# A change to a kernel

A Trainium2 kernel in raw Bass. Each change is traced through the code before it is run; then its result is given, and at the end why.

## The inputs

From the reference program:

~~~python
kernel_name = 'mk_decoder_postln_d1_seqx_r8_ff77a2'
~~~

The reference program's inputs, by name, type and shape:

~~~text
x: float32 [128, 64, 128]
ctx_1024: float32 [128, 64, 128]
L0_attn_W_in: float32 [384, 128]
L0_attn_W_out: float32 [128, 128]
L0_attn_ln_g: float32 [128]
L0_attn_ln_b: float32 [128]
L0_xattn_ln1_g: float32 [128]
L0_xattn_ln1_b: float32 [128]
L0_xattn_ln2_g: float32 [128]
L0_xattn_ln2_b: float32 [128]
L0_xattn_Wq: float32 [128, 1024]
L0_xattn_Wkv: float32 [128, 2048]
L0_xattn_Wo: float32 [1024, 128]
L0_ffn_W1: float32 [8, 128, 512]
L0_ffn_b1: float32 [8, 512]
L0_ffn_W2: float32 [8, 512, 128]
L0_ffn_b2: float32 [8, 128]
L0_ffn_Wg: float32 [128, 8]
L0_ffn_bg: float32 [8]
~~~

## The kernel

This version passes the check below. Parts that the changes do not touch are left out, as marked.

~~~python
import concourse.bass as bass
from concourse import mybir
from contextlib import ExitStack
FFN_ROWS = 256
def ffn_tiles(tokens, experts):
    most = (2 * tokens + experts * (FFN_ROWS - 1)) // FFN_ROWS
    return -(-most // 8) * 8
def decoder_layer(nc, x, ctx_in, w_in, w_out, ln_g, ln_b, ln1_g, ln1_b, ln2_g, ln2_b,
                  w_q, w_kv, w_o, expert_w, w_g, b_g, rot_cos, rot_sin, batch_of, eye,
                  before, expert_ids, region_base, row_ids, tile_ids, x_rows, y_rows, out):
    F32 = mybir.dt.float32
    BF16 = mybir.dt.bfloat16
    I32 = mybir.dt.int32
# ... lines 14 to 16 left out
    AX = mybir.AxisListType
    B, S, D = x.shape
    P = 128
    BT = P // S
    NT = B // BT
# ... lines 22 to 28 left out
    HI_BITS = -(1 << 12)
    F32R = mybir.dt.float32r
    EPS_LN, EPS_L2 = 1e-5, 1e-6
    N = B * S
    E = w_g.shape[1]
# ... lines 34 to 40 left out
    ROW = D + 2
    RING, W_RING = 4, 8
    ZT = 4
# ... lines 44 to 50 stand in the diff
        def sb(name, shape, dt=F32):
            return ctx.enter_context(nc.sbuf_tensor(name, shape, dt))
# ... lines 53 to 56 left out
        ident = sb("ident", [P, P])
        cosb = sb("cosb", [P, ROT])
        sinb = sb("sinb", [P, ROT])
        member = sb("member", [P, BT])
# ... lines 61 to 70 stand in the diff
        score_lo = sb("score_lo", [P, H, D], F32R)
        value_w = sb("value_w", [P, H, D])
# ... lines 73 to 81 left out
        x_raw = sb("x_raw", [P, 2, D])
        c_raw = sb("c_raw", [P, 2, D])
        st_in = sb("st_in", [P, 2, 2, 6])
        mv_in = sb("mv_in", [P, 2, 2, 2])
        ve_in = sb("ve_in", [P, 2, 2])
        rs_in = sb("rs_in", [P, 2, 2])
        x_hat = sb("x_hat", [P, 2, D])
        c_hat = sb("c_hat", [P, 2, D])
# ... lines 90 to 94 left out
        rs_qk = sb("rs_qk", [P, 2, 2])
        turned = sb("turned", [P, 2, 2, ROT])
# ... lines 97 to 121 stand in the diff
        tT = sb("tT", [P, 2, H, P])
        z2 = sb("z2", [P, 2, D])
        st_z2 = sb("st_z2", [P, 2, 6])
        mv_z2 = sb("mv_z2", [P, 2, 2])
        ve_z2 = sb("ve_z2", [P, 2, 1])
        rs_z2 = sb("rs_z2", [P, 2, 1])
        neg_max = sb("neg_max", [P, 2, UP])
        probs = sb("probs", [P, 2, UP, P])
        sums = sb("sums", [P, 2, UP])
# ... lines 131 to 137 stand in the diff
        tri = sb("tri", [P, P])
# ... lines 139 to 142 left out
        rbase = sb("rbase", [P, E])
# ... lines 144 to 159 stand in the diff
        seen = sb("seen", [P, 2, E], BF16)
# ... lines 161 to 163 left out
        pos_i = sb("pos_i", [P, 2, 2], I32)
        routed = sb("routed", [P, 2, 2, ROW])
        pad_row = sb("pad_row", [P, ROW])
        rows = sb("rows", [P, NT, D])
# ... lines 168 to 204 left out
        e_rs = sb("e_rs", [P, RING, ZT])
# ... lines 206 to 211 stand in the diff
        ps_u = pb("ps_u")
        ps_o = pb("ps_o")
        ps_a = pb("ps_a")
        ps_b = pb("ps_b")
# ... lines 216 to 218 left out
        A_AT = ps_a[:, P:P + BT]
        A_O = ps_a[:, 256:384]
# ... lines 221 to 226 stand in the diff
        KVT = ps_u[:, 0:BT * P]
        s_const = sem("s_const")
        s_gains = sem("s_gains")
# ... lines 230 to 234 left out
        half_set = sem("half_set")
        win_kept = sem("win_kept")
        prep_ps = sem("prep_ps")
        prep_act = sem("prep_act")
        prep_dve = sem("prep_dve")
# ... lines 240 to 260 stand in the diff
        s_out = [sem("s_out0"), sem("s_out1")]
# ... lines 262 to 267 left out
        def count(n):
            return max(n, 0) if isinstance(n, int) else n
        def settle(eng):
            eng.nop(nofuse=True)
# ... lines 272 to 287 left out
        def on(t, lag):
            return not isinstance(t, int) or 0 <= t + lag < NT
# ... lines 290 to 293 left out
        def one(t):
            return bass.ds(t, 1)
# ... lines 296 to 306 left out
        BANKS = len(banks)
        def products(k):
            return range(TURNED + 2 * k, TURNED + 2 * k + 2)
        def prep_kept(at):
            return (prep_act, prep_dve)[at % 2], at // 2 + 1
# ... lines 312 to 314 left out
        def _(sp):
            def load(j, q):
# ... lines 317 to 326 stand in the diff
            load(0, 0)
# ... lines 328 to 384 left out
        def half_count(t, p, lag, per):
            if isinstance(t, int):
                return per * ((t + lag) // 2 + 1)
            return (t + (lag - (p + lag) % 2 + 2)) * (per // 2)
        @block.gpsimd
        def _(pool):
# ... lines 391 to 398 stand in the diff
                pool.wait_ge(moments, n_moments)
                nc.gpsimd.tensor_tensor(ve, var, eps[:, 0:var.shape[-1]], ALU.add).then_inc(eps_done, 1)
                pool.wait_ge(eps_done, j + 1)
                nc.gpsimd.tensor_tensor(rs, ve, m_half[:, 0:rs.shape[-1]], ALU.pow).then_inc(rstd_done, 1)
            def scale(t, k):
                n, sl = t * 4 + k, k % 2
                pool.wait_ge(inv_done, n + 1)
# ... lines 406 to 420 left out
            def period(t, c):
                p, up = c % 2, t + 2
                p3, p2 = (p + 3) % 2, p
                for k in range(UNITS):
                    if k == 0 and on(t, -2):
                        rstd(mv_z2[:, p, 1:2], ve_z2[:, p], rs_z2[:, p], eps_ln, z2_moments, t - 1, z2_eps, z2_rstd, t - 2)
                    if on(t, 0):
                        scale(t, k)
# ... lines 429 to 454 stand in the diff
            def ffn(i, q):
                pool.wait_ge(f_y_done, TB * (i + 1))
                settle(pool)
                pool.wait_ge(f_id_done, i + 1)
                for b in range(TB):
                    settle(pool)
# ... lines 461 to 475 left out
        def _(act):
# ... lines 477 to 483 left out
            def keep_prepared(at):
                kind, _, dst = jobs[at]
                bank = banks[at % BANKS]
# ... lines 487 to 493 stand in the diff
                    nc.scalar.activation(dst, bank[:].rearrange("p (c d) -> p c d", c=4), ACT.Copy,
                                         scale=QS_SCALE if kind == "m" else 1.0).then_inc(prep_act, 1)
            for at in range(0, TURNED, 2):
# ... lines 497 to 502 stand in the diff
                act.wait_ge(p_done, count(n - 1))
                for j in range(UP):
                    last = nc.scalar.activation(probs[:, sl, j], ps_s[sl][:, j * P:(j + 1) * P], ACT.Exp,
                                                bias=neg_max[:, sl, j:j + 1], accum_out=sums[:, sl, j:j + 1])
                last.then_inc(exp_done, 1)
            def keep_t(t, k, p):
                n = t * 4 + (k - 2)
                kk = (k - 2) % 4
                pp = p if k > 1 else (p + 1) % 2
# ... lines 512 to 515 left out
            def period(t, c):
                p, up = c % 2, t + 2
                p3, p2, p1 = (p + 3) % 2, p, (p + 1) % 2
                for k in range(UNITS):
                    if isinstance(t, int) and t == FIRST:
# ... lines 521 to 523 left out
                    if on(t, 0):
# ... lines 525 to 534 stand in the diff
                        for j in range(2):
                            nc.scalar.activation(sq_junk[:, j], A_QKV[:, j * D:(j + 1) * D], ACT.Square,
                                                 accum_out=ss_qk[:, p3, j:j + 1]).then_inc(sq_done, 1)
                    if pair_on(t, p):
                        h = 8 * p + 2 * k
                        act.wait_ge(u_ps, 4 * t + (9 + k))
# ... lines 541 to 549 stand in the diff
                    if k and unit_on(t, k - 2):
                        keep_t(t, k, p)
                    if k == 1 and on(up, 3):
                        act.wait_ge(xT_ps, up + 4)
                        nc.scalar.activation(xnT[:, p3], A_XT, ACT.Identity, scale=gcol[:, 0:1],
# ... lines 555 to 562 stand in the diff
            for e in range(E // 2, E):
                at = act.value_load(pad_i[0:1, e:e + 1], min_val=0, max_val=E * CAP - T)
                act.dma_start(x_rows[bass.ds(at, T), :].rearrange("(b p) d -> p b d", p=P),
                              pad_row[:].rearrange("p (o d) -> p o d", o=1).to_broadcast([P, TB, ROW])).then_inc(pad_filled, 16)
            def upper_weights(i, q):
                act.wait_ge(f_w_upper_done, i + 1)
                nc.scalar.activation(f_w1_hi[:, q % 2], f_w_upper[:, q % 2], ACT.Copy).then_inc(f_w1_hi_done, 1)
# ... lines 570 to 593 left out
        def _(dve):
# ... lines 595 to 599 left out
            def keep_prepared(at):
                kind, _, dst = jobs[at]
                bank = banks[at % BANKS]
                dve.wait_ge(prep_ps, at + 1)
                if kind == "t":
                    nc.vector.tensor_copy(dst, bank[:]).then_inc(prep_dve, 1)
                else:
                    nc.vector.tensor_scalar(dst, bank[:].rearrange("p (c d) -> p c d", c=4),
                                            QS_SCALE if kind == "m" else 1.0, None, ALU.mult).then_inc(prep_dve, 1)
            for at in range(1, TURNED, 2):
# ... lines 610 to 615 stand in the diff
                dve.wait_ge(prep_dve, len(jobs) // 2)
                upper = t_flat.rearrange("p (n d) -> p n d", d=D)[:, 0:H]
                nc.vector.tensor_scalar(upper.bitcast(I32), score_w.bitcast(I32), HI_BITS, None,
                                        ALU.bitwise_and).then_inc(upper_done, 1)
                dve.wait_ge(upper_done, 1)
                nc.vector.tensor_copy(score_hi[:], upper).then_inc(score_split, 1)
                nc.vector.tensor_tensor(score_lo[:], score_w, upper, ALU.subtract).then_inc(score_split, 1)
            def period(t, c):
# ... lines 624 to 631 left out
                def inverse_sum(k):
                    n, sl = t * 4 + k, k % 2
                    dve.wait_ge(exp_done, n + 1)
                    nc.vector.reciprocal(inv_sum[:, sl], sums[:, sl]).then_inc(inv_done, 1)
                def keep_pT(k):
                    m, ss = t * 4 + (k - 1), (k - 1) % 2
                    dve.wait_ge(pT_ps, m + 1)
                    dve.wait_ge(t_ps, count(m - 1))
                    nc.vector.tensor_copy(pT[:, ss], ps_pT[:]).then_inc(pT_done, 1)
                def in_sums():
# ... lines 642 to 648 stand in the diff
                    dve.wait_ge(in_stats, 2 * up + (7 + j))
                    settle(dve)
                    nc.vector.bn_aggr(mv_in[:, p3, j], st_in[:, p3, j]).then_inc(in_moments, 1)
                def in_hats():
# ... lines 653 to 660 stand in the diff
                    trn = turned[:, p3].rearrange("p w (i two) -> p w i two", two=2)
                    sn = sinb[:].rearrange("p (o i two) -> p o i two", o=1, two=2)
                    dve.wait_ge(qkv_done, up + 4)
                    for j in range(2):
                        nc.vector.tensor_tensor(trn[:, :, :, j], pairs[:, :, :, 1 - j],
                                                sn[:, :, :, j].to_broadcast([P, 2, ROT // 2]), ALU.mult).then_inc(rot_turned, 1)
# ... lines 667 to 676 left out
                def kv_product():
                    dve.wait_ge(rot_done, up + 4)
                    nc.vector.tensor_tensor(kv_prod[:, p3], qkv[:, p3, D:2 * D], qkv[:, p3, 2 * D:3 * D],
                                            ALU.mult).then_inc(kvp_done, 1)
                def scale_queries():
                    dve.wait_ge(at_ps, up + 4)
                    for b in range(BT):
# ... lines 684 to 691 stand in the diff
                    nc.vector.bn_stats(st_z1[:, p2], z1[:, p2]).then_inc(z1_stats, 1)
                def z1_mean():
                    dve.wait_ge(z1_stats, up + 3)
                    settle(dve)
# ... lines 696 to 739 stand in the diff
                    nc.vector.bn_stats(st_z2[:, p], z2[:, p]).then_inc(z2_stats, 1)
                def z2_mean():
                    dve.wait_ge(z2_stats, t - 1)
                    settle(dve)
# ... lines 744 to 788 stand in the diff
                def seen_add():
                    dve.wait_ge(mask_done, t - 3)
                    dve.wait_ge(rank_ps, t - 4)
                    nc.vector.tensor_tensor(seen[:, 1 - p], seen[:, p], mask[:, p], ALU.add).then_inc(seen_done, 1)
# ... lines 793 to 799 stand in the diff
                    nc.vector.tensor_copy(routed[:, p, :, 0:D],
                                          rows[:, one(t - 4), :].to_broadcast([P, 2, D])).then_inc(rows_kept, 1)
                    nc.vector.tensor_copy(routed[:, p, :, D + 1:D + 2].bitcast(I32).rearrange("p s o -> p o s"),
                                          rids[:, one(t - 4), :]).then_inc(rids_kept, 1)
                def place_all():
                    dve.wait_ge(rank_ps, t - 3)
                    nc.vector.tensor_tensor(pos_all[:, p], B_RANK, rbase[:], ALU.add).then_inc(pos_all_done, 1)
# ... lines 807 to 847 left out
                if isinstance(t, int) and t == FIRST:
# ... lines 849 to 852 left out
                    gate_logits()
# ... lines 854 to 870 stand in the diff
                    split_scores()
# ... lines 872 to 898 stand in the diff
                    gate_ids()
# ... lines 900 to 1008 left out
        def _(pe):
            pe.wait_ge(s_ident, 16)
            pe.wait_ge(s_win, 32)
            def prepare(at):
# ... lines 1013 to 1026 left out
                for c in range(4):
# ... lines 1028 to 1035 left out
                    else:
                        last = nc.tensor.matmul(o, wvT[e, h // 2], wo_raw[e, h // 2], start=True, stop=True)
# ... lines 1038 to 1042 left out
            pe.wait_ge(s_gains, 16 * N_GAINS)
            def score(t, k, c):
                p = c % 2
# ... lines 1046 to 1057 stand in the diff
                    pe.wait_ge(t_done, 4 * t - 1)
                    pe.wait_ge(z2_done, t - 1)
# ... lines 1060 to 1062 left out
                for h in range(lo, hi):
                    last = nc.tensor.matmul(ps_o[:, 0:D], tT[:, (p + 1) % 2, h], value_w[:, h],
# ... lines 1065 to 1067 left out
            def turn_probs(t, k):
                m, ss = t * 4 + (k - 1), (k - 1) % 2
                pe.wait_ge(p_done, m + 1)
                pe.wait_ge(pT_done, m)
                for j in range(UP):
                    last = nc.tensor.transpose(ps_pT[:, j * P:(j + 1) * P], probs_n[:, ss, j], ident[:])
                last.then_inc(pT_ps, 1)
# ... lines 1075 to 1089 stand in the diff
                l_lo = lT_lo[:, pair].rearrange("p l s -> p (l s)")
                for j in range(2):
# ... lines 1092 to 1095 left out
                    last = nc.tensor.matmul(u, score_lo[:, h], l_hi, start=False, stop=True)
                last.then_inc(u_ps, 1)
            def period(t, c):
# ... lines 1099 to 1103 left out
                for k in range(UNITS):
# ... lines 1105 to 1120 left out
                    if k == 0 and on(up, 2):
                        pe.wait_ge(yT_done, 2 * up + 6)
                        nc.tensor.matmul(A_O, yT[:, p2], woutT[:], start=True, stop=True).then_inc(wo_ps, 1)
                    if k == 0 and on(t, -3):
                        pe.wait_ge(x2T_done, t - 2)
                        nc.tensor.matmul(B_GATE, x2T[:, p3], wg_sb[:], start=True, stop=True).then_inc(gate_ps, 1)
# ... lines 1127 to 1139 stand in the diff
                    if k:
                        if k != 2 and pair_on(t, p):
                            latents_part(t, k, c)
                        if unit_on(t, k - 2):
# ... lines 1144 to 1156 stand in the diff
                        pe.wait_ge(pick_done, up + 4)
                        nc.tensor.transpose(A_QT, qkv[:, p3, 0:D], ident[:])
                        nc.tensor.matmul(A_AT, kv_prod[:, p3], k_pick[:, p3], start=True, stop=True).then_inc(at_ps, 1)
            periods(pe, period)
            pe.wait_ge(pos_all_done, NT)
            pe.wait_ge(seen_done, NT + 1)
            nc.tensor.matmul(B_RANK, ones[:], seen[:, NT % 2], start=True, stop=True).then_inc(cnt_ps, 1)
# ... lines 1164 to 1237 left out
    ], axis=2)
# ... lines 1239 to 1262 left out
~~~

## The check

Each version is built for the chip and then run in the instruction-level simulator with its race detector on. The run must end, and the outputs must be finite and agree with the reference within bounds. A version can fail by a data race, a semaphore race, a deadlock, NaN or inf, wrong values, a read of memory that it has not written, or a refusal by the build. The simulator fills memory that was never written with NaN and refuses most reads of bytes that still belong to an earlier tile.

## Change 1, to the kernel above

~~~diff
--- before.py
+++ after.py
@@ -44,7 +44,7 @@
     NZ = NT // ZT
     QS_SCALE = 1.0 / HD ** 0.5
     x_t = x.rearrange("(t b) s d -> t (b s) d", b=BT)
-    ctx_t = ctx_in.rearrange("(t b) s d -> t b s d", b=BT)
+    ctx_t = ctx_in.rearrange("(t b) s d -> t (b s) d", b=BT)
     out_z = out.rearrange("(t b) s d -> t (b s) d", b=BT)
     ctx = ExitStack()
     with ctx:
@@ -61,10 +61,10 @@
         m_half = sb("m_half", [P, ZT])
         gcol = sb("gcol", [P, 1])
         bcol = sb("bcol", [P, 1])
-        g_ctx = sb("g_ctx", [P, D])
-        b_ctx = sb("b_ctx", [P, D])
-        g_lat = sb("g_lat", [P, D])
-        b_lat = sb("b_lat", [P, D])
+        g_ctx = sb("g_ctx", [P, 1])
+        b_ctx = sb("b_ctx", [P, 1])
+        g_lat = sb("g_lat", [P, 1])
+        b_lat = sb("b_lat", [P, 1])
         winT = sb("winT", [P, 3 * D])
         woutT = sb("woutT", [P, D])
         score_hi = sb("score_hi", [P, H, D], F32R)
@@ -97,25 +97,15 @@
         kv_prod = sb("kv_prod", [P, 2, D])
         k_pick = sb("k_pick", [P, 2, BT])
         yT = sb("yT", [P, 2, P])
-        attn_o = sb("attn_o", [P, 2, D])
         z1 = sb("z1", [P, 2, D])
-        x1s = sb("x1s", [P, 2, D])
         st_z1 = sb("st_z1", [P, 2, 6])
         mv_z1 = sb("mv_z1", [P, 2, 2])
-        ve_z1 = sb("ve_z1", [P, 2, 1])
-        rs_z1 = sb("rs_z1", [P, 2, 1])
-        st_x1 = sb("st_x1", [P, 2, 6])
-        mv_x1 = sb("mv_x1", [P, 2, 2])
-        ve_x1 = sb("ve_x1", [P, 2, 1])
-        rs_x1 = sb("rs_x1", [P, 2, 1])
+        ve_z1 = sb("ve_z1", [P, 2, 2])
+        rs_z1 = sb("rs_z1", [P, 2, 2])
         l_hat = sb("l_hat", [P, 2, D])
-        l_scaled = sb("l_scaled", [P, 2, D])
-        c_scaled = sb("c_scaled", [P, 2, D])
-        l_rows = sb("l_rows", [P, 4, D])
-        c_rows = sb("c_rows", [P, 4, D])
-        kv_rows = sb("kv_rows", [P, 2, BT, D])
+        KV_RING = 4
+        kv_rows = sb("kv_rows", [P, KV_RING, BT, D])
         kvT = sb("kvT", [P, 4, 4, S])
-        l_upper = sb("l_upper", [P, 2, P])
         lT_hi = sb("lT_hi", [P, 2, 2, P], F32R)
         lT_lo = sb("lT_lo", [P, 2, 2, P], F32R)
         u_sb = sb("u_sb", [P, 2, 2 * BT, H, S])
@@ -131,7 +121,6 @@
         inv_sum = sb("inv_sum", [P, 2, UP])
         probs_n = sb("probs_n", [P, 2, UP, P])
         pT = sb("pT", [P, 2, UP * P])
-        x2s = sb("x2s", [P, 2, D])
         x2T = sb("x2T", [P, 2, P])
         wg_sb = sb("wg_sb", [P, E])
         bg_sb = sb("bg_sb", [P, E])
@@ -144,16 +133,12 @@
         rids = sb("rids", [P, NT, 2], I32)
         tids = sb("tids", [1, NF])
         logits = sb("logits", [P, 2, E])
-        lmax = sb("lmax", [P, 2, 1])
-        gexp = sb("gexp", [P, 2, E])
-        gsum = sb("gsum", [P, 2, 1])
-        ginv = sb("ginv", [P, 2, 1])
-        gprob = sb("gprob", [P, 2, E])
+        neg_top = sb("neg_top", [P, 2, 1])
+        gexp = sb("gexp", [P, 2, 2])
         top = sb("top", [P, 2, 8])
         top_at = sb("top_at", [P, 2, 8], U32)
         top_atf = sb("top_atf", [P, 2, 2])
         den = sb("den", [P, 2, 1])
-        den_g = sb("den_g", [P, 2, 1])
         den_i = sb("den_i", [P, 2, 1])
         picked = sb("picked", [P, 2, 2, E])
         mask = sb("mask", [P, 2, E], BF16)
@@ -206,6 +191,7 @@
         e_nm = sb("e_nm", [P, RING, ZT])
         eps_ln = sb("eps_ln", [P, ZT])
         eps_l2 = sb("eps_l2", [P, ZT])
+        eps_x1 = sb("eps_x1", [P, 2])
         ps_s = [pb("ps_s0"), pb("ps_s1")]
         ps_pT = pb("ps_pT")
         ps_t = pb("ps_t")
@@ -221,6 +207,7 @@
         B_XT = ps_b[:, 0:P]
         B_RANK = ps_b[:, 128:128 + E]
         B_GATE = ps_b[:, 144:144 + E]
+        KV_BACK = ps_b[:, 256:512]
         F_XT = [ps_o[:, 0:T], ps_a[:, 0:T]]
         F_H = [ps_s, [ps_pT, ps_b]]
         F_Y = [ps_t[:, 0:TB * D], ps_u[:, 0:TB * D]]
@@ -240,21 +227,21 @@
         x_in = [sem("x_in0"), sem("x_in1")]
         c_in = [sem("c_in0"), sem("c_in1")]
         names = """in_stats in_moments in_eps in_rstd x_hat_done c_hat_done xT_ps xnT_done qkv_ps qkv_done sq_done
-        qk_eps qk_rstd rot_turned rot_cosed rot_done kvp_done pick_done at_ps yT_done wo_ps attn_done
-        z1_done z1_stats z1_moments z1_eps z1_rstd x1_done x1_stats x1_moments x1_eps x1_rstd l_hat_done
-        l_scaled_done c_scaled_done kv_done kv_kept kvT_ps kvT_done l_upper_done lT_done upper_done score_split u_ps u_done s_ps max_done exp_done inv_done p_done pT_ps pT_done
+        qk_eps qk_rstd rot_turned rot_cosed rot_done kvp_done pick_done at_ps yT_done wo_ps
+        neg_top_done g_lat_set kv_ps z1_done z1_stats z1_moments z1_eps z1_rstd x1_done l_hat_done
+        kv_done kvT_ps kvT_done lT_done upper_done score_split u_ps u_done s_ps max_done exp_done inv_done p_done pT_ps pT_done
         t_ps t_done o_ps z2_done z2_stats z2_moments z2_eps z2_rstd x2_done
-        x1_kept x2s_done x2T_ps x2T_done gate_ps logits_done lmax_done gexp_done ginv_done gprob_done top_done top_at_done den_done den_g_done den_i_done
+        x2T_ps x2T_done gate_ps logits_done gexp_done top_done top_at_done den_i_done
         weight_done atf_done picked_done mask_done seen_done rows_kept rids_kept rank_ps pos_all_done pos_sel_done pos_f_done
         pos_done pad_ready cnt_ps tab tab_base tab_ready f_xT_ps f_x_upper_done f_xT_done f_w_upper_done f_w1_hi_done f_w1_lo_done f_h_ps f_h_done f_y_ps f_yb_done f_id_done f_y_done
         e_sum_done e_z_done e_stats e_moments e_eps e_rstd e_nm_done e_out_done""".split()
         (in_stats, in_moments, in_eps, in_rstd, x_hat_done, c_hat_done, xT_ps, xnT_done, qkv_ps, qkv_done, sq_done,
-         qk_eps, qk_rstd, rot_turned, rot_cosed, rot_done, kvp_done, pick_done, at_ps, yT_done, wo_ps, attn_done,
-         z1_done, z1_stats, z1_moments, z1_eps, z1_rstd, x1_done, x1_stats, x1_moments, x1_eps, x1_rstd, l_hat_done,
-         l_scaled_done, c_scaled_done, kv_done, kv_kept, kvT_ps, kvT_done, l_upper_done, lT_done, upper_done, score_split, u_ps, u_done, s_ps, max_done, exp_done, inv_done,
+         qk_eps, qk_rstd, rot_turned, rot_cosed, rot_done, kvp_done, pick_done, at_ps, yT_done, wo_ps,
+         neg_top_done, g_lat_set, kv_ps, z1_done, z1_stats, z1_moments, z1_eps, z1_rstd, x1_done, l_hat_done,
+         kv_done, kvT_ps, kvT_done, lT_done, upper_done, score_split, u_ps, u_done, s_ps, max_done, exp_done, inv_done,
          p_done, pT_ps, pT_done, t_ps, t_done, o_ps, z2_done, z2_stats, z2_moments, z2_eps, z2_rstd,
-         x2_done, x1_kept, x2s_done, x2T_ps, x2T_done, gate_ps, logits_done, lmax_done, gexp_done, ginv_done, gprob_done,
-         top_done, top_at_done, den_done, den_g_done, den_i_done, weight_done, atf_done, picked_done, mask_done, seen_done, rows_kept,
+         x2_done, x2T_ps, x2T_done, gate_ps, logits_done, gexp_done,
+         top_done, top_at_done, den_i_done, weight_done, atf_done, picked_done, mask_done, seen_done, rows_kept,
          rids_kept, rank_ps, pos_all_done, pos_sel_done, pos_f_done, pos_done, pad_ready, cnt_ps, tab, tab_base,
          tab_ready, f_xT_ps, f_x_upper_done, f_xT_done, f_w_upper_done, f_w1_hi_done, f_w1_lo_done, f_h_ps, f_h_done, f_y_ps, f_yb_done, f_id_done, f_y_done, e_sum_done, e_z_done, e_stats,
          e_moments, e_eps, e_rstd, e_nm_done, e_out_done) = [sem(n) for n in names]
@@ -317,10 +304,7 @@
                 sp.wait_ge(z1_done, count(j - 1))
                 sp.wait_ge(c_hat_done, count(j - 1))
                 sp.dma_start(x_raw[:, q:q + 1, :], x_t[one(j), :, :].rearrange("t p d -> p t d")).then_inc(x_in[q], 16)
-                sp.dma_start(c_raw[S:P, q:q + 1, :],
-                             ctx_t[one(j), 0, :, :].rearrange("t s d -> s t d")).then_inc(c_in[q], 16)
-                sp.dma_start(c_raw[0:S, q:q + 1, :],
-                             ctx_t[one(j), 1, :, :].rearrange("t s d -> s t d")).then_inc(c_in[q], 16)
+                sp.dma_start(c_raw[:, q:q + 1, :], ctx_t[one(j), :, :].rearrange("t p d -> p t d")).then_inc(c_in[q], 16)
             sp.dma_start(ident[:], eye).then_inc(s_ident, 16)
             sp.dma_start(wq_raw[:], w_q).then_inc(s_wq, 16)
             sp.dma_start(wkv_raw[:], w_kv).then_inc(s_wkv, 16)
@@ -391,8 +375,10 @@
             nc.gpsimd.memset(m_half[:], -0.5).then_inc(half_set, 1)
             nc.gpsimd.memset(eps_ln[:], EPS_LN).then_inc(half_set, 1)
             nc.gpsimd.memset(eps_l2[:], EPS_L2).then_inc(half_set, 1)
+            nc.gpsimd.memset(eps_x1[:, 0:1], EPS_LN / 4).then_inc(half_set, 1)
+            nc.gpsimd.memset(eps_x1[:, 1:2], EPS_LN * EPS_LN / (4 * (1 + EPS_LN))).then_inc(half_set, 1)
             for dst, src in ((g_ctx, ln1_g), (b_ctx, ln1_b), (g_lat, ln2_g), (b_lat, ln2_b)):
-                pool.dma_start(dst[:], src.rearrange("(o d) -> o d", o=1).to_broadcast([P, D])).then_inc(s_gains, 16)
+                pool.dma_start(dst[:], src.rearrange("(p o) -> p o", o=1)).then_inc(s_gains, 16)
             pool.dma_start(wg_sb[:], w_g).then_inc(s_gains, 16)
             pool.dma_start(bg_sb[:], b_g.rearrange("(o d) -> o d", o=1).to_broadcast([P, E])).then_inc(s_gains, 16)
             def rstd(var, ve, rs, eps, moments, n_moments, eps_done, rstd_done, j):
@@ -429,26 +415,22 @@
                     if k == 0 and on(up, 3):
                         rstd(mv_in[:, p3, :, 1], ve_in[:, p3], rs_in[:, p3], eps_ln, in_moments, 2 * up + 8, in_eps, in_rstd, up + 3)
                     if k == 0 and on(up, 2):
-                        rstd(mv_z1[:, p2, 1:2], ve_z1[:, p2], rs_z1[:, p2], eps_ln, z1_moments, up + 3, z1_eps, z1_rstd, up + 2)
+                        rstd(mv_z1[:, p2, 1:2].to_broadcast([P, 2]), ve_z1[:, p2], rs_z1[:, p2], eps_x1, z1_moments, up + 3, z1_eps, z1_rstd, up + 2)
+                    if k == 1 and on(up, 3):
+                        pool.wait_ge(in_rstd, up + 4)
+                        nc.gpsimd.tensor_scalar(c_hat[:, p3], c_raw[:, p3], mv_in[:, p3, 1, 0:1], rs_in[:, p3, 1:2],
+                                                ALU.subtract, ALU.mult).then_inc(c_hat_done, 1)
                     if k == 1 and on(up, 2):
-                        rstd(mv_x1[:, p2, 1:2], ve_x1[:, p2], rs_x1[:, p2], eps_ln, x1_moments, up + 3, x1_eps, x1_rstd, up + 2)
-                    if k == 2 and on(up, 2):
-                        pool.wait_ge(l_hat_done, up + 3)
-                        nc.gpsimd.tensor_tensor(l_scaled[:, p2], l_hat[:, p2], g_lat[:], ALU.mult).then_inc(l_scaled_done, 1)
-                        pool.wait_ge(c_hat_done, up + 3)
-                        nc.gpsimd.tensor_tensor(c_scaled[:, p2], c_hat[:, p2], g_ctx[:], ALU.mult).then_inc(c_scaled_done, 1)
-                        pool.wait_ge(kv_kept, count(4 * t + 4))
-                        pool.wait_ge(l_scaled_done, up + 3)
-                        nc.gpsimd.tensor_tensor(l_rows[:, c], l_scaled[:, p2], b_lat[:], ALU.add).then_inc(kv_done, 1)
-                        pool.wait_ge(c_scaled_done, up + 3)
-                        nc.gpsimd.tensor_tensor(c_rows[:, c], c_scaled[:, p2], b_ctx[:], ALU.add).then_inc(kv_done, 1)
+                        pool.wait_ge(z1_rstd, up + 3)
+                        nc.gpsimd.tensor_scalar(l_hat[:, p2], z1[:, p2], mv_z1[:, p2, 0:1], rs_z1[:, p2, 1:2],
+                                                ALU.subtract, ALU.mult).then_inc(l_hat_done, 1)
                     if k == 2 and on(up, 3):
                         rstd(ss_qk[:, p3], se_qk[:, p3], rs_qk[:, p3], eps_l2, sq_done, 2 * up + 8, qk_eps, qk_rstd, up + 3)
                     if k == 3 and on(t, -4):
                         route(t - 4, p, 0)
                     if k == 1 and on(t, -5):
                         route(t - 5, 1 - p, 1)
-            pool.wait_ge(half_set, 3)
+            pool.wait_ge(half_set, 5)
             pool.wait_ge(s_const, 16 * N_CONST)
             pool.wait_ge(s_gains, 16 * N_GAINS)
             periods(pool, period)
@@ -487,7 +469,7 @@
                 act.wait_ge(prep_ps, at + 1)
                 if kind == "in":
                     nc.scalar.activation(winT[:], bank[:, 0:3 * D], ACT.Copy).then_inc(win_kept, 1)
-                    nc.scalar.activation(woutT[:], bank[:, 3 * D:4 * D], ACT.Copy).then_inc(prep_act, 1)
+                    nc.scalar.activation(woutT[:], bank[:, 3 * D:4 * D], ACT.Copy, scale=0.5).then_inc(prep_act, 1)
                 elif kind == "t":
                     nc.scalar.activation(dst, bank[:], ACT.Copy).then_inc(prep_act, 1)
                 else:
@@ -497,6 +479,7 @@
                 keep_prepared(at)
             act.wait_ge(s_const, 16 * N_CONST)
             act.wait_ge(s_gains, 16 * N_GAINS)
+            act.wait_ge(g_lat_set, 1)
             def exps(t, k):
                 n, sl = t * 4 + k, k % 2
                 act.wait_ge(max_done, n + 1)
@@ -525,10 +508,6 @@
                         exps(t, k)
                     if k == 0 and unit_on(t, -2):
                         keep_t(t, 0, p)
-                    if k == 0 and on(up, 2):
-                        act.wait_ge(wo_ps, up + 3)
-                        act.wait_ge(qk_rstd, up + 3)
-                        nc.scalar.activation(attn_o[:, p2], A_O, ACT.Copy, scale=rs_qk[:, p2, 0:1]).then_inc(attn_done, 1)
                     if k == 2 and on(up, 3):
                         act.wait_ge(qkv_ps, up + 4)
                         nc.scalar.activation(qkv[:, p3], A_QKV, ACT.Copy).then_inc(qkv_done, 1)
@@ -541,9 +520,9 @@
                         nc.scalar.activation(u_sb[:, 1 - c // 2, :, h:h + 2, :].rearrange("p n h s -> p h n s"),
                                              ps_u[:].rearrange("p (h n s) -> p h n s", h=2, s=S), ACT.Copy).then_inc(u_done, 1)
                     if k == 1 and on(t, -3):
-                        act.wait_ge(lmax_done, t - 2)
-                        nc.scalar.activation(gexp[:, p3], logits[:, p3], ACT.Exp, bias=lmax[:, p3, 0:1],
-                                             accum_out=gsum[:, p3, 0:1]).then_inc(gexp_done, 1)
+                        act.wait_ge(neg_top_done, t - 2)
+                        nc.scalar.activation(gexp[:, p3], top[:, p3, 0:2], ACT.Exp, bias=neg_top[:, p3, 0:1],
+                                             accum_out=den[:, p3, 0:1]).then_inc(gexp_done, 1)
                     if k == 3 and on(t, -2):
                         act.wait_ge(x2T_ps, t - 1)
                         nc.scalar.activation(x2T[:, p], B_XT, ACT.Copy).then_inc(x2T_done, 1)
@@ -555,8 +534,18 @@
                                              bias=bcol[:, 0:1]).then_inc(xnT_done, 1)
                     if k == 3 and on(up, 2):
                         act.wait_ge(kvT_ps, up + 3)
-                        nc.scalar.activation(kvT[:, c, 1:3], KVT[:, 0:P].rearrange("p (b s) -> p b s", b=BT), ACT.Copy).then_inc(kvT_done, 1)
-                        nc.scalar.activation(kvT[:, c, 0:4:3], KVT[:, P:2 * P].rearrange("p (b s) -> p b s", b=BT), ACT.Copy).then_inc(kvT_done, 1)
+                        l_part, c_part = (KVT[:, i * P:(i + 1) * P].rearrange("p (b s) -> p b s", b=BT) for i in range(2))
+                        nc.scalar.activation(kvT[:, c, 0:4:2], l_part, ACT.Identity, scale=g_lat[:, 0:1],
+                                             bias=b_lat[:, 0:1]).then_inc(kvT_done, 1)
+                        nc.scalar.activation(lT_hi[:, c // 2, c % 2], KVT[:, 0:P], ACT.Identity, scale=g_lat[:, 0:1],
+                                             bias=b_lat[:, 0:1]).then_inc(kvT_done, 1)
+                        nc.scalar.activation(kvT[:, c, 1:4:2], c_part, ACT.Identity, scale=g_ctx[:, 0:1],
+                                             bias=b_ctx[:, 0:1]).then_inc(kvT_done, 1)
+                    if k == 1 and on(t, 2):
+                        act.wait_ge(kv_ps, t + 3)
+                        act.wait_ge(t_ps, count(4 * (t - 1)))
+                        nc.scalar.activation(kv_rows[:, (t + 2) % KV_RING], KV_BACK.rearrange("p (b d) -> p b d", b=BT),
+                                             ACT.Copy).then_inc(kv_done, 1)
             periods(act, period)
             act.wait_ge(tab_ready, 1)
             act.wait_ge(pad_ready, 5)
@@ -610,6 +599,7 @@
                 keep_prepared(at)
             dve.wait_ge(s_const, 16 * N_CONST)
             dve.wait_ge(s_gains, 16 * N_GAINS)
+            nc.vector.tensor_scalar(g_lat[:], g_lat[:], (1 + EPS_LN) ** -0.5, None, ALU.mult).then_inc(g_lat_set, 1)
             nc.vector.tensor_copy(tri_bf[:], tri[:]).then_inc(pad_ready, 1)
             def split_scores():
                 dve.wait_ge(prep_act, (len(jobs) + 1) // 2)
@@ -642,7 +632,7 @@
                     dve.wait_ge(x_in[p3], half_count(up, p, 3, 16))
                     settle(dve)
                     nc.vector.bn_stats(st_in[:, p3, 0], x_raw[:, p3]).then_inc(in_stats, 1)
-                    dve.wait_ge(c_in[p3], half_count(up, p, 3, 32))
+                    dve.wait_ge(c_in[p3], half_count(up, p, 3, 16))
                     settle(dve)
                     nc.vector.bn_stats(st_in[:, p3, 1], c_raw[:, p3]).then_inc(in_stats, 1)
                 def in_mean(j):
@@ -653,8 +643,6 @@
                     dve.wait_ge(in_rstd, up + 4)
                     nc.vector.tensor_scalar(x_hat[:, p3], x_raw[:, p3], mv_in[:, p3, 0, 0:1], rs_in[:, p3, 0:1],
                                             ALU.subtract, ALU.mult).then_inc(x_hat_done, 1)
-                    nc.vector.tensor_scalar(c_hat[:, p3], c_raw[:, p3], mv_in[:, p3, 1, 0:1], rs_in[:, p3, 1:2],
-                                            ALU.subtract, ALU.mult).then_inc(c_hat_done, 1)
                 qk = qkv[:, p3, 0:2 * D].rearrange("p (w d) -> p w d", w=2)[:, :, 0:ROT]
                 def rot_turn():
                     pairs = qk.rearrange("p w (i two) -> p w i two", two=2)
@@ -684,8 +672,9 @@
                         nc.vector.tensor_scalar(yT[:, p3, b * S:(b + 1) * S], A_QT[:, b * S:(b + 1) * S],
                                                 A_AT[:, b:b + 1], None, ALU.mult).then_inc(yT_done, 1)
                 def z1_sum():
-                    dve.wait_ge(attn_done, up + 3)
-                    nc.vector.scalar_tensor_tensor(z1[:, p2], x_raw[:, p2], 2.0, attn_o[:, p2], ALU.mult, ALU.add).then_inc(z1_done, 1)
+                    dve.wait_ge(wo_ps, up + 3)
+                    dve.wait_ge(qk_rstd, up + 3)
+                    nc.vector.scalar_tensor_tensor(z1[:, p2], A_O, rs_qk[:, p2, 0:1], x_raw[:, p2], ALU.mult, ALU.add).then_inc(z1_done, 1)
                 def z1_sums():
                     dve.wait_ge(z1_done, up + 3)
                     settle(dve)
@@ -696,44 +685,19 @@
                     nc.vector.bn_aggr(mv_z1[:, p2], st_z1[:, p2]).then_inc(z1_moments, 1)
                 def x1_norm():
                     dve.wait_ge(z1_rstd, up + 3)
-                    nc.vector.tensor_scalar(x1s[:, p2], z1[:, p2], mv_z1[:, p2, 0:1], rs_z1[:, p2, 0:1],
+                    nc.vector.tensor_scalar(rows[:, up + 2], z1[:, p2], mv_z1[:, p2, 0:1], rs_z1[:, p2, 0:1],
                                             ALU.subtract, ALU.mult).then_inc(x1_done, 1)
-                    nc.vector.tensor_scalar(rows[:, one(up + 2), :], z1[:, p2:p2 + 1], mv_z1[:, p2, 0:1], rs_z1[:, p2, 0:1],
-                                            ALU.subtract, ALU.mult).then_inc(x1_kept, 1)
-                def x1_sums():
-                    dve.wait_ge(x1_done, up + 3)
-                    settle(dve)
-                    nc.vector.bn_stats(st_x1[:, p2], x1s[:, p2]).then_inc(x1_stats, 1)
-                def x1_mean():
-                    dve.wait_ge(x1_stats, up + 3)
-                    settle(dve)
-                    nc.vector.bn_aggr(mv_x1[:, p2], st_x1[:, p2]).then_inc(x1_moments, 1)
-                def latent_norm():
-                    dve.wait_ge(x1_rstd, up + 3)
-                    nc.vector.tensor_scalar(l_hat[:, p2], x1s[:, p2], mv_x1[:, p2, 0:1], rs_x1[:, p2, 0:1],
-                                            ALU.subtract, ALU.mult).then_inc(l_hat_done, 1)
-                def keep_rows():
-                    dve.wait_ge(kv_done, 2 * t + 4)
-                    dve.wait_ge(t_ps, count(4 * t))
-                    for b in range(BT):
-                        own, other = slice(b * S, (b + 1) * S), slice((1 - b) * S, (2 - b) * S)
-                        nc.vector.tensor_copy(kv_rows[own, p1, b], l_rows[own, (c + 1) % 4]).then_inc(kv_kept, 1)
-                        nc.vector.tensor_copy(kv_rows[other, p1, b], c_rows[other, (c + 1) % 4]).then_inc(kv_kept, 1)
                 def split_latents():
                     c3 = (c + 3) % 4
                     pair, l = c3 // 2, c3 % 2
-                    whole = kvT[:, c3, 1:3].rearrange("p b s -> p (b s)")
-                    dve.wait_ge(kvT_done, 2 * t + 8)
-                    nc.vector.tensor_scalar(l_upper[:, l].bitcast(I32), whole.bitcast(I32), HI_BITS, None,
-                                            ALU.bitwise_and).then_inc(l_upper_done, 1)
-                    dve.wait_ge(l_upper_done, t + 4)
-                    nc.vector.tensor_copy(lT_hi[:, pair, l], l_upper[:, l]).then_inc(lT_done, 1)
-                    nc.vector.tensor_tensor(lT_lo[:, pair, l], whole, l_upper[:, l], ALU.subtract).then_inc(lT_done, 1)
+                    dve.wait_ge(kvT_done, 3 * t + 12)
+                    nc.vector.tensor_tensor(lT_lo[:, pair, l].rearrange("p (b s) -> p b s", s=S), kvT[:, c3, 0:4:2],
+                                            lT_hi[:, pair, l].bitcast(F32).rearrange("p (b s) -> p b s", s=S),
+                                            ALU.subtract).then_inc(lT_done, 1)
                 def z2_sum():
                     dve.wait_ge(o_ps, t - 1)
-                    dve.wait_ge(x1_kept, t - 1)
-                    nc.vector.tensor_tensor(z2[:, p:p + 1], ps_o[:, 0:D].rearrange("p (o d) -> p o d", o=1),
-                                            rows[:, one(t - 2), :], ALU.add).then_inc(z2_done, 1)
+                    dve.wait_ge(x1_done, t - 1)
+                    nc.vector.tensor_tensor(z2[:, p], ps_o[:, 0:D], rows[:, t - 2], ALU.add).then_inc(z2_done, 1)
                 def z2_sums():
                     dve.wait_ge(z2_done, t - 1)
                     settle(dve)
@@ -744,45 +708,33 @@
                     nc.vector.bn_aggr(mv_z2[:, p], st_z2[:, p]).then_inc(z2_moments, 1)
                 def x2_norm():
                     dve.wait_ge(z2_rstd, t - 1)
-                    dve.wait_ge(x2T_ps, count(t - 3))
-                    nc.vector.tensor_scalar(x2s[:, p], z2[:, p], mv_z2[:, p, 0:1], rs_z2[:, p, 0:1],
-                                            ALU.subtract, ALU.mult).then_inc(x2s_done, 1)
-                    nc.vector.tensor_scalar(rows[:, one(t - 2), :], z2[:, p:p + 1], mv_z2[:, p, 0:1], rs_z2[:, p, 0:1],
+                    nc.vector.tensor_scalar(rows[:, t - 2], z2[:, p], mv_z2[:, p, 0:1], rs_z2[:, p, 0:1],
                                             ALU.subtract, ALU.mult).then_inc(x2_done, 1)
                 def gate_logits():
                     dve.wait_ge(gate_ps, t - 2)
                     nc.vector.tensor_tensor(logits[:, p3], B_GATE, bg_sb[:], ALU.add).then_inc(logits_done, 1)
-                def gate_max():
+                def gate_top():
                     dve.wait_ge(logits_done, t - 2)
-                    nc.vector.tensor_reduce(lmax[:, p3], logits[:, p3], axis=AX.X, op=ALU.max, negate=True).then_inc(lmax_done, 1)
-                def gate_inverse():
-                    dve.wait_ge(gexp_done, t - 2)
-                    nc.vector.reciprocal(ginv[:, p3], gsum[:, p3]).then_inc(ginv_done, 1)
-                def gate_probs():
-                    dve.wait_ge(ginv_done, t - 2)
-                    nc.vector.tensor_scalar(gprob[:, p3], gexp[:, p3], ginv[:, p3, 0:1], None, ALU.mult).then_inc(gprob_done, 1)
-                def gate_top():
-                    dve.wait_ge(gprob_done, t - 2)
                     settle(dve)
-                    nc.vector.max(top[:, p3], gprob[:, p3]).then_inc(top_done, 1)
+                    nc.vector.max(top[:, p3], logits[:, p3]).then_inc(top_done, 1)
+                def gate_shift():
+                    dve.wait_ge(top_done, t - 2)
+                    nc.vector.tensor_scalar(neg_top[:, p3], top[:, p3, 0:1], -1.0, None, ALU.mult).then_inc(neg_top_done, 1)
                 def gate_top_at():
                     dve.wait_ge(top_done, t - 2)
                     settle(dve)
-                    nc.vector.max_index(top_at[:, p3], top[:, p3], gprob[:, p3]).then_inc(top_at_done, 1)
-                    nc.vector.tensor_tensor(den[:, p3], top[:, p3, 0:1], top[:, p3, 1:2], ALU.add).then_inc(den_done, 1)
+                    nc.vector.max_index(top_at[:, p3], top[:, p3], logits[:, p3]).then_inc(top_at_done, 1)
                 def gate_ids():
                     dve.wait_ge(top_at_done, t - 2)
                     nc.vector.tensor_copy(top_atf[:, p3], top_at[:, p3, 0:2]).then_inc(atf_done, 1)
-                    dve.wait_ge(den_done, t - 2)
-                    nc.vector.scalar_tensor_tensor(den_g[:, p3], den[:, p3], 0.0, den[:, p3], ALU.is_equal,
-                                                   ALU.add).then_inc(den_g_done, 1)
+                def gate_inverse():
+                    dve.wait_ge(gexp_done, t - 2)
+                    nc.vector.reciprocal(den_i[:, p3], den[:, p3]).then_inc(den_i_done, 1)
                 def gate_picked():
                     dve.wait_ge(atf_done, t - 2)
                     nc.vector.tensor_tensor(picked[:, p3], eids[:].rearrange("p (o e) -> p o e", o=1).to_broadcast([P, 2, E]),
                                             top_atf[:, p3].rearrange("p (s o) -> p s o", o=1).to_broadcast([P, 2, E]),
                                             ALU.is_equal).then_inc(picked_done, 1)
-                    dve.wait_ge(den_g_done, t - 2)
-                    nc.vector.reciprocal(den_i[:, p3], den_g[:, p3]).then_inc(den_i_done, 1)
                 def gate_mask():
                     dve.wait_ge(picked_done, t - 2)
                     nc.vector.tensor_tensor(mask[:, p3], picked[:, p3, 0], picked[:, p3, 1], ALU.add).then_inc(mask_done, 1)
@@ -793,7 +745,7 @@
                 def route_rows():
                     dve.wait_ge(x_routed[p], (t - (p + 4)) * 16)
                     dve.wait_ge(den_i_done, t - 3)
-                    nc.vector.tensor_scalar(routed[:, p, :, D], top[:, p, 0:2], den_i[:, p, 0:1], None,
+                    nc.vector.tensor_scalar(routed[:, p, :, D], gexp[:, p], den_i[:, p, 0:1], None,
                                             ALU.mult).then_inc(weight_done, 1)
                     dve.wait_ge(x2_done, t - 3)
                     settle(dve)
@@ -854,17 +806,17 @@
                 if on(t, -2):
                     x2_norm()
                 if on(t, -3):
-                    gate_max()
+                    gate_top()
                 if on(up, 3):
                     in_hats()
+                if on(t, -3):
+                    gate_shift()
                 if on(t, 0):
                     inverse_sum(1)
                 if unit_on(t, 0):
                     keep_pT(1)
                 if on(up, 2):
                     x1_norm()
-                    x1_sums()
-                    x1_mean()
                 if isinstance(t, int) and t == FIRST:
                     keep_prepared(products(2)[TURNED % 2 == 0])
                 if isinstance(t, int) and t == FIRST + 1:
@@ -872,27 +824,19 @@
                 if on(t, 0):
                     row_max(2)
                 if on(t, -3):
-                    gate_inverse()
-                if on(t, 1):
-                    keep_rows()
-                if on(t, -3):
-                    gate_probs()
+                    gate_top_at()
                 if on(t, 0):
                     inverse_sum(2)
                 if unit_on(t, 1):
                     keep_pT(2)
-                if on(up, 2):
-                    latent_norm()
                 if on(t, -4):
                     place_all()
-                if on(t, -3):
-                    gate_top()
                 if isinstance(t, int) and t == FIRST:
                     keep_prepared(products(3)[TURNED % 2 == 0])
                 if on(t, 0):
                     row_max(3)
                 if on(t, -3):
-                    gate_top_at()
+                    gate_inverse()
                 if on(up, 3):
                     rot_turn()
                 if on(t, -3):
@@ -1046,12 +990,12 @@
                 n, sl, b, hf = t * 4 + k, k % 2, k // 2, k % 2
                 if k == 0:
                     pe.wait_ge(u_done, 4 * t + (8 - 4 * p))
-                    pe.wait_ge(kvT_done, 2 * t + 2)
+                    pe.wait_ge(kvT_done, 3 * t + 3)
                 pe.wait_ge(exp_done, count(n - 1))
                 for j in range(UP):
                     h = hf * HH + 2 * j
                     last = nc.tensor.matmul(ps_s[sl][:, j * P:(j + 1) * P], u_sb[:, c // 2, BT * p + b, h:h + 2].rearrange("p h s -> p (h s)"),
-                                            kvT[:, c, 1 - b:4 - b:2], start=True, stop=True)
+                                            kvT[:, c, 2 * b:2 * b + 2], start=True, stop=True)
                 last.then_inc(s_ps, 1)
             def out_part(t, k, p):
                 if k == 1:
@@ -1075,15 +1019,15 @@
             def weigh(t, k, p):
                 m, ss = t * 4 + (k - 2), (k - 2) % 2
                 b = (k - 2) % 4 // 2
-                pp = p if k > 1 else (p + 1) % 2
                 pe.wait_ge(pT_done, m + 1)
+                pe.wait_ge(kv_done, m // 4 + 1)
                 pe.wait_ge(t_done, m)
-                nc.tensor.matmul(ps_t[:], kv_rows[:, pp, b], pT[:, ss], start=True, stop=True).then_inc(t_ps, 1)
+                nc.tensor.matmul(ps_t[:], kv_rows[:, m // 4 % KV_RING, b], pT[:, ss], start=True, stop=True).then_inc(t_ps, 1)
             def latents_part(t, k, c):
                 p, pair = c % 2, 1 - c // 2
                 if k == 0:
-                    pe.wait_ge(lT_done, 2 * min(t + 4, NT) if isinstance(t, int) else 2 * t + 8)
-                    pe.wait_ge(kvT_done, 2 * min(t + 4, NT) if isinstance(t, int) else 2 * t + 8)
+                    pe.wait_ge(lT_done, min(t + 4, NT) if isinstance(t, int) else t + 4)
+                    pe.wait_ge(kvT_done, 3 * min(t + 4, NT))
                     pe.wait_ge(score_split, 2)
                 pe.wait_ge(u_done, 4 * t + (8 + k))
                 l_hi = lT_hi[:, pair].rearrange("p l s -> p (l s)")
@@ -1127,13 +1071,15 @@
                     if k == 2 and on(t, -4):
                         pe.wait_ge(mask_done, t - 3)
                         pe.wait_ge(seen_done, t - 3)
-                        pe.wait_ge(logits_done, min(t - 2, NT) if isinstance(t, int) else t - 2)
+                        pe.wait_ge(logits_done, min(t - 2, NT))
+                        pe.wait_ge(kv_done, min(t + 3, NT))
                         nc.tensor.matmul(B_RANK, ones[:], seen[:, p], start=True, stop=False)
                         nc.tensor.matmul(B_RANK, tri_bf[:], mask[:, p], start=False, stop=True).then_inc(rank_ps, 1)
                     if k == 3 and on(t, -2):
-                        pe.wait_ge(x2s_done, t - 1)
+                        pe.wait_ge(x2_done, t - 1)
                         pe.wait_ge(pos_all_done, count(t - 3))
-                        nc.tensor.transpose(B_XT, x2s[:, p], ident[:]).then_inc(x2T_ps, 1)
+                        pe.wait_ge(kv_done, min(t + 3, NT))
+                        nc.tensor.transpose(B_XT, rows[:, t - 2], ident[:]).then_inc(x2T_ps, 1)
                     if k == 2 and on(up, 3):
                         pe.wait_ge(xnT_done, up + 4)
                         nc.tensor.matmul(A_QKV, xnT[:, p3], winT[:], start=True, stop=True).then_inc(qkv_ps, 1)
@@ -1144,13 +1090,20 @@
                             weigh(t, k, p)
                     if k == 1 and on(up, 3):
                         pe.wait_ge(x_hat_done, up + 4)
-                        pe.wait_ge(attn_done, up + 3)
+                        pe.wait_ge(z1_done, up + 3)
                         nc.tensor.transpose(A_XT, x_hat[:, p3], ident[:]).then_inc(xT_ps, 1)
+                    if k == 1 and on(t, 2):
+                        pe.wait_ge(logits_done, count(min(t - 2, NT)))
+                        for b in range(BT):
+                            last = nc.tensor.transpose(KV_BACK[:, b * D:(b + 1) * D],
+                                                       kvT[:, (t + 2) % 4, 2 * b:2 * b + 2].rearrange("p n s -> p (n s)"), ident[:])
+                        last.then_inc(kv_ps, 1)
                     if k == 3 and on(up, 2):
-                        pe.wait_ge(kv_done, 2 * up + 6)
+                        pe.wait_ge(l_hat_done, up + 3)
+                        pe.wait_ge(c_hat_done, up + 3)
                         pe.wait_ge(u_done, count(4 * t + 12))
-                        nc.tensor.transpose(KVT[:, 0:P], l_rows[:, c], ident[:])
-                        last = nc.tensor.transpose(KVT[:, P:2 * P], c_rows[:, c], ident[:])
+                        nc.tensor.transpose(KVT[:, 0:P], l_hat[:, p2], ident[:])
+                        last = nc.tensor.transpose(KVT[:, P:2 * P], c_hat[:, p2], ident[:])
                         last.then_inc(kvT_ps, 1)
                     if k == 3 and on(up, 3):
                         pe.wait_ge(kvp_done, up + 4)
~~~

### Trace

1. Hunks in order.
- `ctx_t` becomes `t (b s) d`; one context load per tile, `c_in` per-tile count 32 to 16.
- `g_ctx, b_ctx, g_lat, b_lat` shrink to `[P, 1]`, loaded one value per partition.
- Row buffers (`attn_o`, `x1s`, `l_rows`, `c_rows`, `l_upper`, `x2s` and others) go; `ve_z1`, `rs_z1` widen to two columns; `kv_rows` becomes a ring of 4; `eps_x1` is added.
- Gate: `lmax`, `gprob`, `den_g` go; `neg_top`, a 2-wide `gexp` and an ACT-written `den` come.
- `KV_BACK = ps_b[:, 256:512]`, semaphore `kv_ps`.
- Pool: `c_hat`, `l_hat` by `tensor_scalar`; `half_set` 3 to 5.
- ACT: `woutT` scaled 0.5; gains applied on the way out of `KVT`; `lT_hi` written; `kv_rows` copied from `KV_BACK`.
- DVE: `z1_sum` reads `A_O`; `rows` written directly; `split_latents` does one subtract.
- PE: `kvT_done` counts by 3, `KV_BACK` transposes, new `kv_done` waits, and `rows` feeds the `B_XT` transpose.

2. Algebra of z1. `woutT` carries 0.5 and `z1 = A_O*rs + x_raw`, half of the old value. Its variance is v/4, so `EPS_LN / 4` gives the same first norm. The second norm of x1 is (z-m)/sqrt(v(1+e)+e²). In halved units the epsilon is e²/(4(1+e)), as the second memset has it, times (1+e)^-0.5, which is put into `g_lat`. That multiply follows the DVE `s_gains` wait, and ACT waits `g_lat_set`. Values agree.

3. Gains. After the transpose the partitions of `KVT` are the D features, so `[P, 1]` scale and bias fit D = 128. The ScalarE page of the Trainium skill states `func(scale * in + bias)` with per-partition operands. Legal.

4. Key order. `kvT[:, c, 0:4:2]` holds latents of b = 0, 1 and `1:4:2` holds context. Score reads `2*b:2*b+2`, that is [latent b, context b]. `KV_BACK` transposes the same pair, so rows of `kv_rows[..., b]` come in the order of the probability columns. Both ends agree.

5. `kvT_done`. Period t writes tile t+4, three increments. `split_latents` waits 3t+12, which is tiles 0 to t+3, and subtracts tile t+3 (`c3`). For t = -2 that is 6: tiles 0 and 1. `lT_done` then reaches t+4, and `latents_part` asks for t+4. Score asks 3t+3, tile t included. At the end `3 * min(t + 4, NT)` is reached at 3·NT.

6. `lT_hi` reuse: does ACT overwrite it under PE? At c = 0, ACT writes pair 0 after `kvT_ps` of this period; pair 0 was read in the periods with c = 2, 3, earlier on PE. PE matmuls complete in order. Safe. `lT_lo` subtracts the stored `lT_hi`; how the F32R store rounds is not stated by the Trainium skill, so a loss of the low half remains a small risk.

7. `KV_BACK` shares a bank with `B_XT`, `B_RANK` and `B_GATE`; the PSUM page makes any two engines in one bank and quadrant a collision. PE writes it at k == 1, period t.
- DVE reading `B_GATE`: `logits_done` t-2 covers this period's gate.
- DVE reading `B_RANK`: the k == 3 wait of period t-1, `pos_all_done` t-4, covers the last rank.
- ACT reading `B_XT`: the k == 0 gate matmul waited `x2T_done` t-2, all earlier tiles.
ACT's read of `KV_BACK` is closed by `kv_done` t+3 before rank (k == 2) and before `B_XT` (k == 3).

8. Early trips have no rank or `B_XT`: does the t = -1 transpose overwrite tile 0's `KV_BACK`? `latents_part(-1, 0, c)` waits `u_done` 4·(-1)+8 = 4, met by ACT's copy at k == 3 of t = -2, issued after the k == 1 `kv_rows` copy on a strict FIFO engine. At t = 0 the count is 8, likewise. The call conditions are partly left out, but these counts put the first pair at t = -2.

9. `kv_rows` ring: ACT writes slot (t+2)%4 waiting `t_ps` 4(t-1), which covers tile t-2, far ahead of the needed tile. `weigh` waits `kv_done` m//4+1. At t = 0, k = 2: m = 0, slot 0, count 1, produced at t = -2. At k = 0, 1 it uses tile t-1.

10. Pool buffers. `c_hat` of tile t+5 is written in period t and transposed in t+1. The slot's rewrite in t+2 follows `z1_moments` of t+2, hence `wo_ps` of t+2, issued after the k == 3 transposes of t+1. `l_hat` and `z1` close by the same chain, as PE waits `l_hat_done`. `mv_in` and `c_raw` close through SP's `c_hat_done` wait before the load that DVE's `bn_stats` awaits.

11. Cycles: pool k == 0 supplies `in_rstd` and `z1_rstd` for DVE before pool's k == 1 `scale`. PE's k == 2 wait on `kv_done` needs ACT's k == 1 work, fed by PE's k == 1 instructions. `z1_done` needs `wo_ps` from k == 0. No cycle appears in the printed order.

12. Gate: top-2 of logits equals top-2 of softmax, and exp(top - max)/sum is the renormalised weight. DVE reads `gexp` one period later; ACT rewrites it two periods on, after a later `neg_top_done`. `B_XT` from `rows` waits `x2_done`, and no later write touches that row.

13. Runtime t. The code carries `isinstance(t, int)` branches, while new lines use `min(t - 2, NT)`, `(t + 2) % KV_RING` and `rows[:, t - 2]` unguarded. With a register-valued t, Python's `min` could fail or choose a wrong constant. `periods` is left out, so whether t is ever a register is not shown. This stays open as the chief risk.

14. Weighing: values, counts, bank sharing and buffer reuse close. The riskiest new access is `KV_BACK`, closed by `logits_done`, the `kv_done` waits and the early `u_done` counts. The unguarded `min` rests on an unseen line and could spoil the build or a wait. The forecast is a pass with that reservation.

Verdict before the run: it passes the check (chance of passing: 60 in 100).

### Result

The version passed the check. It also gave the right result on a Trainium2 chip.

## Why change 1 passed

A near version failed with a data race:

~~~text
PsumBankConflict: PSUM bank conflict (core 0): PE WRITE(ps_b) and the earlier Activation READ(ps_b) both use PSUM bank 7, partitions 0-31, and nothing orders them: the earlier instruction is Activation instruction #143 and engine PE is only synchronized with Activation instructions through #137.
Prior Instruction I-5650 : ACT Activation wait:S[t_ps]>=4 out=[dt.float32@kv_rows_set:[[1024, 128], [1, 256]]] in=[dt.float32@ps_b_set+256:[[512, 128], [1, 256]], 0, 1, 0] func=ActivationFunctionType.Copy  update:S[kv_done]++1
[cut]
~~~

From that version to this one:

~~~diff
--- before.py
+++ after.py
@@ -542,5 +542,5 @@
                         nc.scalar.activation(kvT[:, c, 1:4:2], c_part, ACT.Identity, scale=g_ctx[:, 0:1],
                                              bias=b_ctx[:, 0:1]).then_inc(kvT_done, 1)
-                    if k == 2 and on(t, 2):
+                    if k == 1 and on(t, 2):
                         act.wait_ge(kv_ps, t + 3)
                         act.wait_ge(t_ps, count(4 * (t - 1)))
@@ -1072,5 +1072,6 @@
                         pe.wait_ge(mask_done, t - 3)
                         pe.wait_ge(seen_done, t - 3)
-                        pe.wait_ge(logits_done, min(t - 2, NT) if isinstance(t, int) else t - 2)
+                        pe.wait_ge(logits_done, min(t - 2, NT))
+                        pe.wait_ge(kv_done, min(t + 3, NT))
                         nc.tensor.matmul(B_RANK, ones[:], seen[:, p], start=True, stop=False)
                         nc.tensor.matmul(B_RANK, tri_bf[:], mask[:, p], start=False, stop=True).then_inc(rank_ps, 1)
@@ -1078,11 +1079,6 @@
                         pe.wait_ge(x2_done, t - 1)
                         pe.wait_ge(pos_all_done, count(t - 3))
+                        pe.wait_ge(kv_done, min(t + 3, NT))
                         nc.tensor.transpose(B_XT, rows[:, t - 2], ident[:]).then_inc(x2T_ps, 1)
-                    if k == 2 and on(t, 2):
-                        pe.wait_ge(kv_done, t + 2)
-                        for b in range(BT):
-                            last = nc.tensor.transpose(KV_BACK[:, b * D:(b + 1) * D],
-                                                       kvT[:, (t + 2) % 4, 2 * b:2 * b + 2].rearrange("p n s -> p (n s)"), ident[:])
-                        last.then_inc(kv_ps, 1)
                     if k == 2 and on(up, 3):
                         pe.wait_ge(xnT_done, up + 4)
@@ -1097,4 +1093,10 @@
                         pe.wait_ge(z1_done, up + 3)
                         nc.tensor.transpose(A_XT, x_hat[:, p3], ident[:]).then_inc(xT_ps, 1)
+                    if k == 1 and on(t, 2):
+                        pe.wait_ge(logits_done, count(min(t - 2, NT)))
+                        for b in range(BT):
+                            last = nc.tensor.transpose(KV_BACK[:, b * D:(b + 1) * D],
+                                                       kvT[:, (t + 2) % 4, 2 * b:2 * b + 2].rearrange("p n s -> p (n s)"), ident[:])
+                        last.then_inc(kv_ps, 1)
                     if k == 3 and on(up, 2):
                         pe.wait_ge(l_hat_done, up + 3)
~~~

The easiest break was `KV_BACK`, in the same PSUM bank as `B_XT`, `B_RANK` and `B_GATE`. The PSUM page gives the rule: two engines on one bank and quadrant at once collide, even at disjoint columns.

At k == 1 ACT reads `KV_BACK`. Before PE writes the bank again, the rank matmul and the `B_XT` transpose wait `kv_done` `min(t + 3, NT)`, which includes this period's copy. From t = 2 that also covers the next period's gate and `KV_BACK` writes. Earlier, `u_done` `count(4 * t + 12)` at k == 3 does it: ACT signals its k == 3 `u_sb` copy after the k == 1 `kv_rows` copy.

In the near version PE wrote `KV_BACK` and ACT read it at k == 2, and of PE's writes to that bank only the next `KV_BACK` transposes waited `kv_done`. The blamed read waits `t_ps>=4`; 4 * (t - 1) = 4 gives t = 2, the first period with a `B_XT` transpose. The message does not name the PE instruction; likely it is that transpose at k == 3, which waited only `x2_done` and `pos_all_done`. The final line there asks `kv_done` 5, the copies of t = -2 to 2. Moving the transposes to k == 1 puts the rank matmul after them, hence its own `kv_done` wait.

The trace in hindsight. The forecast was right. Step 7 decided it: it found the shared bank and the two `kv_done` waits that the near version lacked, and step 8 covered the early periods.

Step 9 is false in "far ahead of the needed tile": slot (t+2)%4 last held tile t-2, whose four `weigh` matmuls end at `t_ps` 4(t-1), so the wait is exactly the needed count, with no slack.

Step 13 rested on the left-out `periods`; the build and run settle its `min` doubt. Step 6's rounding doubt is settled for this check, since the values agreed, and on the chip.

To carry over. When a new region is placed in an already shared PSUM bank, list every access, read or write, by another engine to that bank and quadrant, earlier and later, and check that each is ordered against the new region's write and read, not only the next write to the same columns.
